# A change to a kernel

A Trainium2 kernel in raw Bass. Each change is traced through the code before it is run; then its result is given, and at the end why.

## The inputs

From the reference program:

~~~python
kernel_name = 'mk_recurrent_d1_jaxref_r8_9f6400'
~~~

The reference program's inputs, by name, type and shape:

~~~text
L0_attn_x: float32 [8, 256, 256]
L0_attn_w_dq: float32 [192, 256]
L0_attn_w_uq: float32 [256, 192]
L0_attn_w_dkv: float32 [64, 256]
L0_attn_w_uk: float32 [256, 64]
L0_attn_w_uv: float32 [256, 64]
L0_attn_w_qr: float32 [1024, 192]
L0_attn_w_kr: float32 [1024, 256]
L0_attn_w_out: float32 [256, 256]
L0_ffn_Wq: float32 [256, 256]
L0_ffn_Wk: float32 [256, 256]
L0_ffn_Wv: float32 [256, 256]
L0_ffn_Wo: float32 [256, 256]
L0_ffn_w_ln1: float32 [256]
L0_ffn_w_ln2: float32 [256]
L0_ffn_Wr: float32 [8, 256]
L0_ffn_Wg: float32 [8, 512, 256]
L0_ffn_Wu: float32 [8, 512, 256]
L0_ffn_Wd: float32 [8, 256, 512]
~~~

## The kernel

This version passes the check below. Parts that the changes do not touch are left out, as marked.

~~~python
from contextlib import ExitStack
import numpy as np
import concourse.bass as bass
from concourse import mybir
F32 = mybir.dt.float32
F32R = mybir.dt.float32r
BF16 = mybir.dt.bfloat16
U32 = mybir.dt.uint32
ALU = mybir.AluOpType
ACT = mybir.ActivationFunctionType
AX = mybir.AxisListType
P = 128
B, S, E = 8, 256, 256
H, D, RD = 16, 16, 64
CQ, CKV = 192, 64
NE, FF = 8, 512
T = B * S
TT = T // P
ET = E // P
HW = RD + D
MROW = HW
G = 4
NG = H // G
PADV = 32
ST = 64
MROW2 = 3 * D
V1 = D
QC, KC, VC = 0, H * HW, 2 * H * HW
Q2C = VC + H * D
V2C = Q2C + 2 * H * D
WC = V2C + H * D
# ... lines 32 to 37 stand in the diff
WG, WU, WD = 0, ET * FF, 2 * ET * FF
WE = WD + IT * E
def wait(engine, semaphore, value):
# ... lines 41 to 47 stand in the diff
            return stack.enter_context(nc.sbuf_tensor(name, shape, dt))
        def sem(name):
            return ctx.enter_context(nc.semaphore(name))
        xn = sb("xn", [P, TT, E])
        s_dram = nc.dram_tensor("mla_branch", (T, E), F32).ap()
        s_view = s_dram.rearrange("(t p) e -> p t e", p=P)
        idf = sb("idf", [P, P])
# ... lines 55 to 62 left out
        early = ExitStack()
        late = ExitStack()
        cos_t = sb("cos_t", [P, ET, HW], F32, early)
        sin_t = sb("sin_t", [P, ET, RD], F32, early)
        wh = sb("wh", [P, ET, WC], F32R, early)
        wl = sb("wl", [P, ET, WC], F32R, early)
        ln1 = sb("ln1", [P, ET], F32, early)
        xb = sb("xb", [P, 2, E], F32, early)
        rb = sb("rb", [P, 2], F32, early)
        xth = sb("xth", [P, ET, S], F32R, early)
        xtl = sb("xtl", [P, ET, S], F32R, early)
        tok = sb("tok", [P, 4, G, P], F32, early)
# ... lines 75 to 86 stand in the diff
        w_uqr_raw = sb("w_uqr_raw", [P, 2, H * HW], F32, prep)
        w_dq_raw = sb("w_dq_raw", [P, 2, E], F32, prep)
        w_dkv_raw = sb("w_dkv_raw", [CKV, E], F32, prep)
        w_ukv_raw = sb("w_ukv_raw", [CKV, 2 * H * D], F32, prep)
# ... lines 91 to 96 stand in the diff
        wo2 = sb("wo2", [P, ET, E], F32, late)
        qt2 = sb("qt2", [P, H, S], F32R, late)
        kt2 = sb("kt2", [P, H // 2, S], F32R, late)
        v2 = sb("v2", [P, 2, H, PADV], F32, late)
        ex = sb("ex", [P, 2 * G, 3 * P], F32, late)
        ov = sb("ov", [P, NG, S], F32, late)
        rec = sb("rec", [P, 2, H], F32, late)
        otk = sb("otk", [P, 2, H, D], F32, late)
# ... lines 105 to 111 stand in the diff
        raw = sb("raw", [P, 2, WE], F32, moe)
        weh = sb("weh", [P, 2, WE], F32R, moe)
        wel = sb("wel", [P, 2, WE], F32R, moe)
        x2h = sb("x2h", [P, ET, T], F32R, moe)
        x2l = sb("x2l", [P, ET, T], F32R, moe)
# ... lines 117 to 134 left out
        ps = [ctx.enter_context(nc.psum_tensor(f"ps{i}", [P, 512], F32)) for i in range(8)]
# ... lines 136 to 138 left out
        s_k = sem("constants_loaded")
        s_x = [sem("x_first_half_loaded"), sem("x_second_half_loaded")]
        cast = sem("masks_cast")
        clear = sem("pads_set")
# ... lines 143 to 159 left out
        roped = sem("rope_products")
# ... lines 161 to 168 left out
        mtr1 = sem("mla_max_transposed")
        mte1 = sem("mla_max_kept")
# ... lines 171 to 176 stand in the diff
        rc1 = sem("mla_reciprocal")
        on1 = sem("mla_heads_normalised")
        fb1 = sem("mla_heads_back")
        of1 = sem("mla_heads_back_kept")
        o1 = sem("mla_out")
# ... lines 182 to 188 stand in the diff
        tr2 = sem("mha_transposed")
        t2e = sem("mha_qk_kept")
        t2o = sem("mha_q_odd_kept")
        m2d = sem("mha_scores")
        mx2 = sem("mha_max")
        mtr2 = sem("mha_max_transposed")
        mte2 = sem("mha_max_kept")
        md2 = sem("mha_max_row")
        st2 = sem("mha_scores_t")
        ex2 = sem("mha_exp")
        pv2 = sem("mha_pv")
        ov2 = sem("mha_heads_kept")
# ... lines 201 to 206 left out
        x2d = sem("ffn_residual")
# ... lines 208 to 237 left out
        fin = sem("result_ready")
        s_out = sem("stored")
# ... lines 240 to 251 stand in the diff
        @block.sync
        def _(sp):
            for dst, src in ((w_dq_raw[0:P, 0, :], w_dq[0:P, :]), (w_dq_raw[0:CQ - P, 1, :], w_dq[P:CQ, :]),
                             (w_uqr_raw[0:P, 0, :], w_uqr[0:P, :]), (w_uqr_raw[0:CQ - P, 1, :], w_uqr[P:CQ, :]),
                             (w_dkv_raw[:, :], w_dkv), (w_ukv_raw[:, :], w_ukv)):
                sp.dma_start(dst, src).then_inc(s_lr, 16)
            for dst, src in ((w_cols_raw[:, :, :], w_cols.rearrange("(m p) n -> p m n", p=P)),
                             (ln1[:, :], w_ln1)):
                sp.dma_start(dst, src).then_inc(s_w, 16)
            for dst, src in ((ln2[:, :], w_ln2),
                             (wr[:, :, :], w_r.rearrange("(m p) n -> p m n", p=P)),
                             (wo1[:, :, :], w_out.rearrange("(m p) e -> p m e", p=P)),
                             (wo2[:, :, :], w_o.rearrange("(m p) e -> p m e", p=P))):
# ... lines 265 to 277 stand in the diff
            with sp.Fori(0, last) as b:
                row1(b)
# ... lines 280 to 283 left out
            def load(e, s):
                sp.dma_start(raw[:, s, :], w_experts[e, :, :]).then_inc(rawd[s], 16)
            sp.wait_ge(pv1, NG * B)
            load(0, 0)
            sp.dma_start(iot[:, :, :], experts_iota).then_inc(iotd, 16)
            load(1, 1)
            store_s(last)
            sp.wait_ge(x2d, B)
            sp.wait_ge(sst, 16 * B)
            sp.dma_start(xr[:, :, :], x.rearrange("(t p) e -> p t e", p=P)).then_inc(xrd, 16)
            sp.dma_start(s_tok[:, :, :], s_view).then_inc(xrd, 16)
            with sp.Fori(0, NE // 2 - 1) as i:
                for s in range(2):
                    sp.wait_ge(weld, 2 * i + s + 1)
                    sp.dma_start(raw[:, s, :],
# ... lines 299 to 301 left out
            for j in range(TT // 4):
                sp.wait_ge(fin, j + 1)
                sp.dma_start(o_v[:, 4 * j:4 * j + 4, :], xr[:, 4 * j:4 * j + 4, :]).then_inc(s_out, 16)
            sp.wait_ge(s_out, 16 * (TT // 4))
        @block.gpsimd
        def _(pool):
            nc.gpsimd.memset(mhalf[:, :], -0.5)
# ... lines 309 to 331 stand in the diff
        def order(step_proj, step_tr, after):
            for i in range(2 * 9 + 2):
# ... lines 334 to 339 left out
        def _(pe):
            def mm(o, a, m, start, stop, **k):
                return nc.tensor.matmul(o, a, m, start=start, stop=stop, skip_group_check=True, **k)
            pe.wait_ge(s_lr, 16 * 6)
            w = 0
            for m in range(ET):
                cols = slice(m * P, (m + 1) * P)
                for c in range(NG + 1):
                    if w >= 8:
                        pe.wait_ge(combl, w - 7)
                    if c < NG:
                        o = ps[w % 8][:, 0:CH]
                        mm(o, w_dq_raw[:, 0, cols], w_uqr_raw[:, 0, c * CH:(c + 1) * CH], True, False)
                        i = mm(o, w_dq_raw[0:CQ - P, 1, cols], w_uqr_raw[0:CQ - P, 1, c * CH:(c + 1) * CH],
# ... lines 354 to 366 left out
            def max_t(b, negm, mx, mtr):
                wait(pe, mx, 16 * b + H)
                for t in range(2):
                    i = nc.tensor.transpose(ps[2][0:H, t * P:(t + 1) * P], negm[:, t, :], idf[:, :])
                i.then_inc(mtr, 1)
            def project_heads(b, ov_, fa, on_, fb, of_, wo, od):
                def to_tokens():
                    wait(pe, ov_, NG * b + NG)
                    for tt in range(2):
                        for g in range(NG):
                            i = nc.tensor.transpose(ps[6 + tt][:, g * P:(g + 1) * P],
                                                    ov[:, g, tt * P:(tt + 1) * P], idf[:, :])
                    i.then_inc(fa, 1)
                def back():
                    wait(pe, on_, b + 1)
                    for e in range(ET):
                        for tt in range(2):
                            a = otk[:, tt, :, :].rearrange("p h c -> p (h c)")[:, e * P:(e + 1) * P]
                            i = nc.tensor.transpose(ps[6][:, (2 * e + tt) * P:(2 * e + tt + 1) * P], a, idf[:, :])
                    i.then_inc(fb, 1)
                def project():
                    wait(pe, of_, b + 1)
                    for tt in range(2):
                        for e in range(ET):
                            i = mm(ps[7][:, tt * E:(tt + 1) * E], otf[:, e, tt * P:(tt + 1) * P], wo[:, e, :],
# ... lines 392 to 394 left out
            def close1(b):
                return project_heads(b, ov1, fa1, on1, fb1, of1, wo1, o1)
# ... lines 397 to 403 stand in the diff
                        i = nc.tensor.transpose(ps[0][:, (2 * e + tt) * P:(2 * e + tt + 1) * P],
                                                xb[:, tt, e * P:(e + 1) * P], idf[:, :])
                i.then_inc(tr0, 1)
            def stage_p1(b, after):
                wait(pe, v2d, b)
                wait(pe, xtld, b + 1)
                def step_proj(i):
                    tt, c = i // 9, i % 9
                    if i >= 2:
# ... lines 413 to 415 left out
                        else:
                            wait(pe, roped, 16 * b + 8 * (j // 9) + j % 9 + 1)
# ... lines 418 to 420 left out
                    else:
                        proj(ps[i % 2][:, 0:H * D], VC, H * D, tt).then_inc(p1d, 1)
                def step_tr(i, n):
                    wait(pe, tokd, 16 * b + n + 1)
                    if n == 0:
                        wait(pe, mte2, b)
                    if n >= 2:
                        wait(pe, qke, 16 * b + n - 1)
                    for j in range(G):
                        t = nc.tensor.transpose(ps[2 + n % 2][:, j * P:(j + 1) * P], tok[:, n % 4, j, :],
                                                idf[:, :])
                    t.then_inc(tr1, 1)
                order(step_proj, step_tr, after)
            def project_qk2(b, tt):
# ... lines 435 to 441 stand in the diff
                proj(ps[1][:, 0:H * D], V2C, H * D, 0)
                proj(ps[1][:, H * D:2 * H * D], V2C, H * D, 1).then_inc(p2d, 1)
            def stage_p2(b, after):
                max_t(b, negm1, mx1, mtr1)
# ... lines 446 to 461 stand in the diff
                for t in range(2):
                    mm(o[:, t * S:(t + 1) * S], q[:, t * P:(t + 1) * P], k, True, False)
                    i = mm(o[:, 3 * P * t:3 * P * t + P], idb[:, :], maskb[:, 0, :], False, True)
# ... lines 465 to 477 left out
            def max2(b):
                def head(h):
                    if h == 0:
                        wait(pe, t2e, 8 * b + 8)
                        wait(pe, t2o, 4 * b + 4)
                    if h >= 2:
# ... lines 484 to 493 stand in the diff
                        wait(pe, ov_, NG * b + g - 1)
                    for k, (o0, e0, n) in enumerate(((0, P, S), (P, 0, P))):
                        for j in range(G):
                            h = G * g + j
                            i = mm(ps[6 + g % 2][PADV * j:PADV * (j + 1), o0:o0 + n], v[:, k, h, :],
                                   ex[:, h % (2 * G), e0:e0 + n], k == 0, k == 1, tile_position=(0, PADV * j))
                    i.then_inc(pv, 1)
                for h in range(H):
                    if h >= 2:
                        wait(pe, ex_, 16 * b + h - 1)
                    scores_t(h, ps[4 + h % 2]).then_inc(st, 1)
                    max_head(h)
                    if h >= G and h % G == G - 1:
                        values(h // G - 1)
# ... lines 508 to 517 stand in the diff
                mm(o[:, 2 * P:4 * P], kt2[:, h // 2, 0:P], qt2[:, h, :], True, False)
                return mm(o[:, 2 * P:3 * P], idb[:, :], maskb[:, 1, :], False, True)
            def stage_t1(b, after):
                def before_h0():
# ... lines 522 to 542 stand in the diff
                    to_tokens, back, project = close2(b - 1)
                    after2 = {0: to_tokens, 5: back}
# ... lines 545 to 549 left out
                if more:
                    to_tokens, back, project = close1(b)
                    stage_p1(b + 1, {0: lambda: max_t(b, negm2, mx2, mtr2), 1: to_tokens, 4: back, 7: project,
                                     17: lambda: project_qk2(b + 1, 0)})
                    stage_t2(b, max1(b + 1), next_mha(b + 1))
                else:
                    max_t(b, negm2, mx2, mtr2)
                    closing = dict(zip((0, 3, 5), close1(b)))
# ... lines 558 to 565 left out
                return ps[t % 4] if t < EARLY else ps[6 + t % 2]
            def route_transpose(t):
# ... lines 568 to 574 stand in the diff
                for e in range(ET):
                    i = nc.tensor.transpose(route_bank(t)[:, e * P:(e + 1) * P], xb2[:, t % 2, e * P:(e + 1) * P],
                                            idf[:, :])
                i.then_inc(tr3, 1)
            def route_logits(t):
                wait(pe, ytd, t + 1)
                for e in range(ET):
                    i = mm(route_bank(t)[:, E:E + NE], yt[:, t % 2, e, :], wr[:, e, :], e == 0, e == ET - 1)
                i.then_inc(lgd, 1)
            transpose_x(0)
            stage_p1(0, {17: lambda: project_qk2(0, 0)})
# ... lines 586 to 589 left out
            with pe.Fori(1, last) as b:
# ... lines 591 to 615 left out
            def expert(e, s, first, final):
# ... lines 617 to 632 left out
                with pe.Fori(1 if first else 0, NC - 1) as c:
# ... lines 634 to 642 left out
            with pe.Fori(1, NE // 2 - 1) as i:
# ... lines 644 to 648 left out
        def _(act):
            def copy(o, a):
                return nc.scalar.activation(o, a, ACT.Copy)
            for j in range(2):
# ... lines 653 to 659 stand in the diff
                for c in range(NG + 1):
                    w = (NG + 1) * m + c
                    act.wait_ge(comb, w + 1)
                    o = ps[w % 8]
                    if c < NG:
                        copy(wh[:, m, QC + c * CH:QC + (c + 1) * CH], o[:, 0:CH]).then_inc(combh, 1)
                    else:
                        copy(wh[:, m, KC:VC].rearrange("p (h c) -> p h c", h=H)[:, :, RD:HW],
                             o[:, 0:H * D].rearrange("p (h c) -> p h c", h=H))
                        copy(wh[:, m, VC:VC + H * D], o[:, H * D:2 * H * D]).then_inc(combh, 1)
            products_high(0)
            act.wait_ge(s_w, 16 * 2)
            for m in range(ET):
                copy(rope_part(wh, m), w_cols_raw[:, m, 0:H * RD].rearrange("p (h c) -> p h c", h=H)).then_inc(wfh, 1)
            products_high(1)
# ... lines 675 to 687 stand in the diff
            def rounded(b, g):
                wait(act, qke, 16 * b + 10 + 2 * (g // 2))
                wait(act, m1d, 16 * b + 2 * max(g - 1, 0))
                copy(kr[:, g % 2, :, :], kt[:, 2 * g:2 * g + 2, :]).then_inc(rkd, 1)
            def x_high(b):
                wait(act, tr0, b + 1)
                wait(act, p2d, 3 * b)
# ... lines 695 to 701 stand in the diff
                    if i % 9 == 8:
                        wait(act, p1d, 18 * b + i + 1)
                        copy(v1[:, i // 9, :, 0:D],
                             ps[i % 2][:, 0:H * D].rearrange("p (h c) -> p h c", h=H)).then_inc(v1d, 1)
                def step_tr(i, n):
                    wait(act, tr1, 16 * b + n + 1)
                    g, tt = n % 8 // 2, n // 8
# ... lines 709 to 720 stand in the diff
                for tt in range(2):
                    i = nc.scalar.activation(v2[:, tt, :, 0:D],
                                             ps[1][:, tt * H * D:(tt + 1) * H * D].rearrange("p (h c) -> p h c", h=H),
# ... lines 724 to 740 stand in the diff
                def keep(g):
                    if g == 0:
                        fa_before()
                    wait(act, pv, NG * b + g + 1)
                    copy(ov[:, g, :], ps[6 + g % 2][:, 0:S]).then_inc(ov_, 1)
                for h in range(H):
                    g = h // G
                    wait(act, st, 16 * b + h + 1)
                    if h % G == 0 and g >= 2:
                        wait(act, pv, NG * b + g - 1)
                    nc.scalar.activation(ex[:, h % (2 * G), :], ps[4 + h % 2][:, P:4 * P], ACT.Exp,
                                         scale=scale).then_inc(ex_, 1)
                    if h in (9, 13):
                        keep((h - 9) // G)
# ... lines 755 to 757 left out
            act.wait_ge(clear, 2)
            def batch(b, first, more):
# ... lines 760 to 763 left out
                exps(b, st1, ex1, pv1, ov1, lambda: wait(act, pv2, NG * b), lambda: wait(act, fa2, b),
                     float(HW) ** -0.5, after)
# ... lines 766 to 776 stand in the diff
                        keep_back(b, fb1, of1, o1)
                    after[3] = scaled3
                exps(b, st2, ex2, pv2, ov2, lambda: wait(act, pv1, NG * b + NG), lambda: wait(act, fa1, b + 1),
                     float(D) ** -0.5, after)
                if not more:
                    keep_back(b, fb2, of2, o2)
            def scaled(t):
# ... lines 784 to 787 left out
                for e in range(ET):
                    a = nc.scalar.activation(yt[:, t % 2, e, :], o[:, e * P:(e + 1) * P], ACT.Copy,
                                             scale=ln2[:, e:e + 1])
                a.then_inc(ytd, 1)
# ... lines 792 to 801 stand in the diff
            batch(last, False, False)
# ... lines 803 to 817 left out
            with act.Fori(2, NE * NC) as n:
# ... lines 819 to 824 left out
        def _(dve):
            def copy(o, a):
                return nc.vector.tensor_copy(o, a)
            def minus(o, a, b):
                return nc.vector.tensor_tensor(o, a, b.bitcast(F32), ALU.subtract)
# ... lines 830 to 841 left out
            def products_low(m):
                for c in range(NG + 1):
# ... lines 844 to 846 left out
                    if c < NG:
                        cs = slice(QC + c * CH, QC + (c + 1) * CH)
                        minus(wl[:, m, cs], o[:, 0:CH], wh[:, m, cs]).then_inc(combl, 1)
                    else:
# ... lines 851 to 853 left out
                        minus(wl[:, m, cs], o[:, H * D:2 * H * D], wh[:, m, cs]).then_inc(combl, 1)
            products_low(0)
            dve.wait_ge(powd, 1)
            nc.vector.tensor_tensor(msq[:, :], mv[:, :, 1], rstd[:, :], ALU.mult).then_inc(msd, 1)
            dve.wait_ge(msd, 1)
            nc.vector.tensor_tensor(msq[:, :], msq[:, :], rstd[:, :], ALU.mult).then_inc(msd, 1)
# ... lines 860 to 868 left out
            def mha_weights_low():
                for m in range(ET):
                    dve.wait_ge(wfh, ET + m + 1)
                    nc.vector.scalar_tensor_tensor(out=wl[:, m, Q2C:WC], in0=w_cols_raw[:, m, H * RD:],
                                                   scalar=ln1[:, m:m + 1], in1=wh[:, m, Q2C:WC].bitcast(F32),
                                                   op0=ALU.mult, op1=ALU.subtract).then_inc(wdone, 1)
            def copy_batch(b):
                wait(dve, tr0, b)
                copy(xb[:, :, :], xn[:, bass.ds(2 * b, 2), :]).then_inc(xbd, 1)
            def copy_rms1(b):
                wait(dve, v2d, b)
                copy(rb[:, :], rms1[:, bass.ds(2 * b, 2)]).then_inc(rbd, 1)
# ... lines 881 to 897 left out
            def keep_s(b):
                wait(dve, sst, 16 * b)
                copy(s_b[:, :, :].rearrange("p t e -> p (t e)"), ps[7][:, :]).then_inc(sd, 1)
            def keep_x2(b):
                a = xn[:, bass.ds(2 * b, 2), :]
                nc.vector.tensor_tensor(a, ps[7][:, :].rearrange("p (t e) -> p t e", t=2), a, ALU.add).then_inc(x2d, 1)
# ... lines 904 to 911 left out
            def stage_p1(b, after):
                for n in range(16):
# ... lines 914 to 918 left out
                    a = ps[i % 2][:, 0:CH].rearrange("p (h c) -> p h c", h=G)
                    nc.vector.tensor_tensor(tok[:, n % 4, :, 0:HW], a,
                                            cos_t[:, tt:tt + 1, :].broadcast_to([P, G, HW]), ALU.mult)
                    sw = a[:, :, 0:RD].rearrange("p h (s d) -> p h s d", s=2)[:, :, ::-1, :]
                    sn = sin_t[:, tt:tt + 1, :].broadcast_to([P, G, RD]).rearrange("p h (s d) -> p h s d", s=2)
                    nc.vector.tensor_tensor(swp[:, n % 2, :, :].rearrange("p h (s d) -> p h s d", s=2), sw, sn,
                                            ALU.mult).then_inc(roped, 1)
                    after.get(n, lambda: None)()
            def rounded(b, g):
                wait(dve, qke, 16 * b + 9 + 2 * (g // 2))
                wait(dve, m1d, 16 * b + 2 * max(g - 1, 0))
                copy(qr[:, g % 2, :, :], qt[:, 2 * g:2 * g + 2, :]).then_inc(rrd, 1)
            def stage_m1(b, after):
                wait(dve, mtr1, b)
                for h in range(H):
                    if h % 2 == 0 and 2 <= h < H - 2:
# ... lines 935 to 945 stand in the diff
                nc.vector.tensor_reduce(negm[:, 0, col:col + 1], o[:, 0:P], AX.X, ALU.max, negate=True)
# ... lines 947 to 978 stand in the diff
                if not more:
# ... lines 980 to 985 left out
                if more:
# ... lines 987 to 993 stand in the diff
                    scale_tokens(0)
# ... lines 995 to 1003 left out
            def stats_x2(b):
                dve.wait_ge(x2d, b + 1)
# ... lines 1006 to 1008 left out
            def mean_squares2(k):
# ... lines 1010 to 1014 left out
                nc.vector.tensor_tensor(msq[:, t], mv[:, t, 0], mv[:, t, 0], ALU.mult).then_inc(ms2, 1)
# ... lines 1016 to 1018 left out
            def scale_tokens(t):
                wait(dve, rm2, 1 if t < EARLY else 2)
                wait(dve, tr3, t - 1)
                nc.vector.tensor_scalar(xb2[:, t % 2, :], xn[:, t, :], rstd[:, t:t + 1], None,
                                        ALU.mult).then_inc(xb2d, 1)
            def keep_columns(t):
                wait(dve, ytd, t + 1)
                cs = slice(t * P, (t + 1) * P)
                copy(x2h[:, :, cs], yt[:, t % 2, :, :]).then_inc(x2hd, 1)
                wait(dve, x2hd, t + 1)
                minus(x2l[:, :, cs], yt[:, t % 2, :, :], x2h[:, :, cs]).then_inc(x2ld, 1)
            def keep_logits(t):
                wait(dve, lgd, t + 1)
# ... lines 1032 to 1037 stand in the diff
            mha_weights_low()
            later = {n: lambda n=n: normalised(n + 2).then_inc(xnd, 1) for n in range(TT - 2)}
            stage_p1(0, {**later, TT - 2: lambda: rounded(0, 0), TT - 1: lambda: rounded(0, 1)})
# ... lines 1041 to 1047 stand in the diff
            batch(last, False, False)
            PIECES = 4
            def split_piece(e, s, k):
                cs = slice(k * WE // PIECES, (k + 1) * WE // PIECES)
# ... lines 1052 to 1054 left out
                copy(weh[:, s, cs], raw[:, s, cs]).then_inc(wehd, 1)
                wait(dve, wehd, PIECES * e + k + 1)
                i = minus(wel[:, s, cs], raw[:, s, cs], weh[:, s, cs])
# ... lines 1058 to 1065 left out
            def gates():
                dve.wait_ge(top, 2 * TT)
                nc.vector.tensor_tensor(gate[:, 0, :], mx[:, :, 1], mx[:, :, 0], ALU.subtract).then_inc(gch, 1)
# ... lines 1069 to 1075 left out
                nc.vector.tensor_tensor(gate[:, 3, :], gate[:, 1, :], gate[:, 2, :], ALU.mult).then_inc(gch, 1)
                dve.wait_ge(gch, 4)
                dve.wait_ge(iotd, 16)
                for j in range(2):
                    nc.vector.tensor_tensor(pick[:, j, :, :], iot[:, :, :],
                                            ixf[:, :, j:j + 1].broadcast_to([P, TT, NE]), ALU.is_equal).then_inc(gch, 1)
                    dve.wait_ge(gch, 5 + 2 * j)
                    nc.vector.tensor_tensor(pick[:, j, :, :], pick[:, j, :, :],
                                            gate[:, 2 + j, :].unsqueeze(2).broadcast_to([P, TT, NE]),
                                            ALU.mult).then_inc(gch, 1)
# ... lines 1086 to 1089 left out
            def product(n, it):
                dve.wait_ge(ud, n + 1)
                dve.wait_ge(sgd, n + 1)
                nc.vector.tensor_tensor(hf[:, it % 2, :], ps[2 + it % 2][:, :], sg[:, it % 2, :],
                                        ALU.mult).then_inc(hfd, 1)
                dve.wait_ge(hfd, n + 1)
                copy(hh[:, it % 2, :], hf[:, it % 2, :]).then_inc(hhd, 1)
                dve.wait_ge(hhd, n + 1)
                minus(hl[:, it % 2, :], hf[:, it % 2, :], hh[:, it % 2, :]).then_inc(hld, 1)
            def add_y(e, c):
                dve.wait_ge(dd, 16 * e + 4 * c + 4)
                for t in range(TC // P):
                    a = xn[:, bass.ds(4 * c + t, 1), :].rearrange("p o e -> p (o e)")
                    w_ = cw[:, bass.ds(e, 1), bass.ds(4 * c + t, 1)].rearrange("p a b -> p (a b)")
                    i = nc.vector.scalar_tensor_tensor(out=a, in0=ps[4 + t // 2][:, (t % 2) * E:(t % 2 + 1) * E],
                                                       scalar=w_, in1=a, op0=ALU.mult, op1=ALU.add)
                i.then_inc(yd, 1)
            def expert(e, s, first, final):
                def chunk(c, n, between):
                    for it in range(1, IT):
                        product(n + it, it)
# ... lines 1111 to 1118 stand in the diff
                    with dve.Fori(c0 + 1, NC) as c:
                        chunk(c, 16 * e + 4 * c, lambda k: None)
                else:
                    with dve.Fori(0, NC - 1) as c:
# ... lines 1123 to 1155 left out
            for j in range(TT // 4):
                t = slice(4 * j, 4 * j + 4)
                dve.wait_ge(gld, j + 1)
                nc.vector.tensor_tensor(s_tok[:, t, :], s_tok[:, t, :], gl[:, :, :], ALU.mult).then_inc(mud, 1)
                dve.wait_ge(mud, j + 1)
                nc.vector.tensor_tensor(xr[:, t, :], xr[:, t, :], s_tok[:, t, :], ALU.add).then_inc(fin, 1)
def laid_out(f):
    a = {k: np.asarray(v) for k, v in f.items()}
    dt = np.float32
    def per_head(w, rows):
        return w.reshape(H, rows, w.shape[1])
    w_uqr = np.concatenate([per_head(a["L0_attn_w_qr"], RD), per_head(a["L0_attn_w_uq"], D)], 1).reshape(H * HW, CQ).T
    w_ukv = np.concatenate([a["L0_attn_w_uk"], a["L0_attn_w_uv"]], 0).T
    w_cols = np.concatenate([a["L0_attn_w_kr"], a["L0_ffn_Wq"], a["L0_ffn_Wk"], a["L0_ffn_Wv"]], 0).T
    def lhs(w):
        return w.T.reshape(ET, P, FF).transpose(1, 0, 2).reshape(P, ET * FF)
    experts = np.stack([np.concatenate([
        lhs(a["L0_ffn_Wg"][e]), lhs(a["L0_ffn_Wu"][e]),
        a["L0_ffn_Wd"][e].T.reshape(IT, P, E).transpose(1, 0, 2).reshape(P, IT * E)], 1) for e in range(NE)])
    pos = np.arange(S, dtype=dt)
    inv = (1.0 / 10000.0 ** (np.arange(0, RD, 2, dtype=dt) / RD)).astype(dt)
    ang = (pos[:, None] * inv[None, :]).astype(dt)
    c, s = np.cos(ang), np.sin(ang)
    cosines = np.concatenate([c, c, np.ones((S, D), dt)], 1).reshape(2, P, HW).transpose(1, 0, 2)
# ... lines 1180 to 1186 stand in the diff
        w_dkv=a["L0_attn_w_dkv"], w_ukv=w_ukv, w_out=a["L0_attn_w_out"].T, w_o=a["L0_ffn_Wo"].T,
        w_ln1=a["L0_ffn_w_ln1"].reshape(ET, P).T, w_ln2=a["L0_ffn_w_ln2"].reshape(ET, P).T,
        w_r=a["L0_ffn_Wr"].T, w_experts=experts, **{k: v.astype(dt) for k, v in consts.items()})
    return {k: np.ascontiguousarray(v) for k, v in r.items()}
def kernel(**inputs):
# ... lines 1192 to 1197 left out
    out = nc.dram_tensor("out_0", (T, E), F32, kind="ExternalOutput").ap()
    build(nc, out=out, **args)
    r = run_bass_kernel_spmd(nc, [{f"in_{k}": v for k, v in arrays.items()}], core_ids=[0])
    return r.results[0]["out_0"].reshape(B, S, E)
~~~

## The check

Each version is built for the chip and then run in the instruction-level simulator with its race detector on. The run must end, and the outputs must be finite and agree with the reference within bounds. A version can fail by a data race, a semaphore race, a deadlock, NaN or inf, wrong values, a read of memory that it has not written, or a refusal by the build. The simulator fills memory that was never written with NaN and refuses most reads of bytes that still belong to an earlier tile.

## Change 1, to the kernel above

~~~diff
--- before.py
+++ after.py
@@ -32,6 +32,7 @@
 CH = G * HW
 EPS = 1e-5
 BIG = -1e30
+BOUND = 1e30
 IT = FF // P
 TC = 512
 NC = T // TC
@@ -41,7 +42,7 @@
     if not isinstance(value, int) or value > 0:
         engine.wait_ge(semaphore, value)
 def build(nc, x, w_cols, w_dq, w_uqr, w_dkv, w_ukv, w_out, w_o, w_ln1, w_ln2, w_r, w_experts,
-          cosines, sines, ident, mask, mask_t, experts_iota, out):
+          cosines, sines, ident, mask, mask_t, seen_t, experts_iota, out):
     ctx = ExitStack()
     with ctx:
         def sb(name, shape, dt=F32, stack=ctx):
@@ -75,12 +76,10 @@
         swp = sb("swp", [P, 2, G, RD], F32, early)
         qr = sb("qr", [P, 2, 2, S], F32R, early)
         kr = sb("kr", [P, 2, 2, S], F32R, early)
-        y2 = sb("y2", [P, 2, H, D], F32, early)
-        qs = sb("qs", [P, H, ST], F32R, early)
-        ks = sb("ks", [P, H, ST], F32R, early)
+        qs = sb("qs", [P, 2, H, ST], F32R, early)
+        ks = sb("ks", [P, 2, H, ST], F32R, early)
         v1 = sb("v1", [P, 2, H, PADV], F32, early)
         negm1 = sb("negm1", [P, 2, H], F32, early)
-        mt1 = sb("mt1", [H, S], F32, early)
         prep = ExitStack()
         mask_f = sb("mask_f", [P, 2, P], F32, prep)
         w_cols_raw = sb("w_cols_raw", [P, ET, H * RD + 3 * E], F32, prep)
@@ -91,6 +90,7 @@
         prep.close()
         qt = sb("qt", [P, H, S], F32, early)
         kt = sb("kt", [P, H, S], F32, early)
+        seen = sb("seen", [P, 1, P], F32, late)
         idb = sb("idb", [P, P], BF16, late)
         maskb = sb("maskb", [P, 2, P], BF16, late)
         wo1 = sb("wo1", [P, ET, E], F32, late)
@@ -105,7 +105,7 @@
         otf = sb("otf", [P, ET, S], F32, late)
         s_b = sb("s_b", [P, 2, E], F32, late)
         negm2 = sb("negm2", [P, 2, H], F32, late)
-        mt2 = sb("mt2", [H, S], F32R, late)
+        mt = sb("mt", [H, S], F32R, late)
         late.close()
         early.close()
         moe = ExitStack()
@@ -171,6 +171,7 @@
         md1 = sem("mla_max_row")
         st1 = sem("mla_scores_t")
         ex1 = sem("mla_exp")
+        exm1 = sem("mla_exp_masked")
         pv1 = sem("mla_pv")
         ov1 = sem("mla_heads_kept")
         fa1 = sem("mla_heads_to_tokens")
@@ -182,7 +183,6 @@
         sd = sem("mla_out_kept")
         sst = sem("mla_out_stored")
         p2d = sem("mha_projected")
-        y2d = sem("mha_qk_scaled")
         v2d = sem("mha_v_kept")
         hi2 = sem("mha_qk_high")
         s2d = sem("mha_qk_stacked")
@@ -240,12 +240,13 @@
         last = B - 1
         N_DIRECT = 2 * ET
         N_COMB = ET * (NG + 1)
-        SPLIT_Q, SPLIT_K = 3, 7
         EARLY = TT - 2
         ROUTED = (slice(0, EARLY), slice(EARLY, TT))
         def normalised(t):
             return nc.vector.tensor_scalar(xn[:, t, :], xn[:, t, :], mv[:, t, 0:1], rstd[:, t:t + 1],
                                            ALU.subtract, ALU.mult)
+        def bank2(u):
+            return ps[(3, 2, 0)[u % 3]]
         def rope_part(w, m):
             return w[:, m, KC:VC].rearrange("p (h c) -> p h c", h=H)[:, :, 0:RD]
         block = ctx.enter_context(nc.Block())
@@ -265,13 +266,13 @@
                 sp.dma_start(dst, src).then_inc(s_c, 16)
             def row1(b):
                 sp.wait_ge(mte1, b + 1)
-                sp.dma_start(qt[MROW:MROW + 1, :, :], mt1[:, :]).then_inc(md1, 16)
+                sp.dma_start(qt[MROW:MROW + 1, :, :], mt[:, :].bitcast(F32)).then_inc(md1, 16)
             def row2(b):
                 sp.wait_ge(mte2, b + 1)
                 for e in range(2):
                     r = ST * e + MROW2
                     sp.dma_start(qt2[r:r + 1, e:H:2, :].bitcast(F32),
-                                 mt2[e * H // 2:(e + 1) * H // 2, :].bitcast(F32)).then_inc(md2, 16)
+                                 mt[e * H // 2:(e + 1) * H // 2, :].bitcast(F32)).then_inc(md2, 16)
             def store_s(b):
                 sp.wait_ge(sd, b + 1)
                 sp.dma_start(s_view[:, bass.ds(2 * b, 2), :], s_b[:, :, :]).then_inc(sst, 16)
@@ -309,23 +310,26 @@
             nc.gpsimd.memset(tok[:, :, :, RD:P], 0.0)
             nc.gpsimd.memset(v1[:, :, :, :], 0.0)
             nc.gpsimd.memset(v2[:, :, :, :], 0.0)
-            nc.gpsimd.memset(ks[:, :, :].bitcast(F32), 0.0)
-            nc.gpsimd.memset(qs[:, :, :].bitcast(F32), 0.0).then_inc(clear, 1)
+            nc.gpsimd.memset(ks[:, :, :, :].bitcast(F32), 0.0)
+            nc.gpsimd.memset(qs[:, :, :, :].bitcast(F32), 0.0).then_inc(clear, 1)
             pool.wait_ge(clear, 1)
             nc.gpsimd.memset(v1[:, :, :, V1:V1 + 1], 1.0)
             nc.gpsimd.memset(v2[:, :, :, V1:V1 + 1], 1.0)
             nc.gpsimd.memset(tok[:, 1:4:2, :, MROW:MROW + 1], 1.0)
-            nc.gpsimd.memset(ks[:, :, MROW2:MROW2 + 1].bitcast(F32), 1.0)
+            nc.gpsimd.memset(ks[:, :, :, MROW2:MROW2 + 1].bitcast(F32), 1.0)
             nc.gpsimd.memset(qt2[:, :, :].bitcast(F32), 0.0).then_inc(clear, 1)
             pool.wait_ge(st_b, TT + 1)
             nc.gpsimd.tensor_tensor(rstd[:, :], msq[:, :], mhalf[:, :], ALU.pow).then_inc(powd, 1)
             pool.wait_ge(msd, 3)
             nc.gpsimd.tensor_tensor(rms1[:, :], msq[:, :], mhalf[:, :], ALU.pow).then_inc(rmd, 1)
-            with pool.Fori(0, B) as b:
+            def rope_sums(b):
                 for n in range(2 * 2 * NG):
-                    pool.wait_ge(roped, 16 * b + n + 1)
+                    wait(pool, roped, 16 * b + n + 1)
                     t = tok[:, n % 4, :, 0:RD]
                     nc.gpsimd.tensor_tensor(t, t, swp[:, n % 2, :, :], ALU.add).then_inc(tokd, 1)
+            rope_sums(0)
+            with pool.Fori(1, B) as b:
+                rope_sums(b)
             for k, t in enumerate(ROUTED):
                 pool.wait_ge(ms2, 2 * k + 2)
                 nc.gpsimd.tensor_tensor(rstd[:, t], msq[:, t], mhalf[:, t], ALU.pow).then_inc(rm2, 1)
@@ -397,7 +401,7 @@
             def close2(b):
                 return project_heads(b, ov2, fa2, on2, fb2, of2, wo2, o2)
             def transpose_x(b):
-                wait(pe, y2d, 2 * b)
+                wait(pe, t2e, 8 * b)
                 wait(pe, xbd, b + 1)
                 for e in range(ET):
                     for tt in range(2):
@@ -435,7 +439,7 @@
                 if tt == 0:
                     wait(pe, roped, 16 * b + 16)
                 else:
-                    wait(pe, y2d, 2 * b + 1)
+                    wait(pe, s2d, 4 * b + 2)
                 proj(ps[0][:, :], Q2C, 2 * H * D, tt).then_inc(p2d, 1)
             def project_v2(b):
                 wait(pe, v1d, 2 * b + 2)
@@ -446,16 +450,16 @@
                 for u in range(8):
                     if u == 1:
                         wait(pe, mte1, b + 1)
-                    if u % 2 == 0:
-                        wait(pe, s2d, 4 * b + u // 2 + 1)
-                    if u >= 2:
-                        wait(pe, t2e, 8 * b + u - 1)
-                        if (u - 2) % 4 < 2:
-                            wait(pe, t2o, 4 * b + 2 * ((u - 2) // 4) + u % 2 + 1)
-                    a = (qs, ks)[u % 4 // 2][:, :, :].rearrange("p h c -> p (h c)").bitcast(F32)
+                    if u % 4 == 0:
+                        wait(pe, s2d, 4 * b + u // 2 + 2)
+                    if u >= 3:
+                        wait(pe, t2e, 8 * b + u - 2)
+                        if (u - 3) % 2 == 0:
+                            wait(pe, t2o, 4 * b + (u - 3) // 2 + 1)
+                    a = (qs, ks)[u % 2][:, u // 4, :, :].rearrange("p h c -> p (h c)").bitcast(F32)
                     for j in range(4):
-                        p0 = (4 * (u % 2) + j) * P
-                        i = nc.tensor.transpose(ps[3 - u % 2][:, j * P:(j + 1) * P], a[:, p0:p0 + P], idf[:, :])
+                        p0 = (4 * (u // 2 % 2) + j) * P
+                        i = nc.tensor.transpose(bank2(u)[:, j * P:(j + 1) * P], a[:, p0:p0 + P], idf[:, :])
                     i.then_inc(tr2, 1)
                     after.get(u, lambda: None)()
             def raw_scores(o, q, k):
@@ -484,10 +488,10 @@
                         wait(pe, mx2, 16 * b + h - 1)
                     raw_scores(ps[2 + h % 2], qt2[:, h, :], kt2[:, h // 2, :]).then_inc(m2d, 1)
                 return head
-            def heads(b, scores_t, st, ex_, pv, ov_, v, before_h0, before_pv0, max_head, after):
+            def heads(b, scores_t, st, ex_, exm, pv, ov_, v, before_h0, before_pv0, max_head, after):
                 before_h0()
                 def values(g):
-                    wait(pe, ex_, 16 * b + G * (g + 1))
+                    wait(pe, exm, 16 * b + G * (g + 1))
                     if g == 0:
                         before_pv0()
                     if g >= 2:
@@ -508,10 +512,8 @@
                     after.get(h, lambda: None)()
                 values(NG - 1)
             def scores1(h, o):
-                mm(o[:, P:2 * P], kt[:, h, P:S], qt[:, h, P:S], True, False)
-                mm(o[:, P:2 * P], idb[:, :], maskb[:, 1, :], False, True)
-                mm(o[:, 2 * P:4 * P], kt[:, h, 0:P], qt[:, h, :], True, False)
-                return mm(o[:, 2 * P:3 * P], idb[:, :], maskb[:, 1, :], False, True)
+                mm(o[:, P:2 * P], kt[:, h, P:S], qt[:, h, P:S], True, True)
+                return mm(o[:, 2 * P:4 * P], kt[:, h, 0:P], qt[:, h, :], True, True)
             def scores2(h, o):
                 mm(o[:, 0:2 * P], kt2[:, h // 2, P:S], qt2[:, h, :], True, False)
                 mm(o[:, P:2 * P], idb[:, :], maskb[:, 1, :], False, True)
@@ -522,21 +524,21 @@
                     wait(pe, ex2, 16 * b)
                     wait(pe, md1, 16 * b + 16)
                     wait(pe, v1d, 2 * b + 2)
-                heads(b, scores1, st1, ex1, pv1, ov1, v1, before_h0, lambda: wait(pe, x2d, b), max2(b), after)
+                heads(b, scores1, st1, ex1, exm1, pv1, ov1, v1, before_h0, lambda: wait(pe, x2d, b), max2(b), after)
             def stage_t2(b, max_head, after):
                 def before_h0():
                     wait(pe, ex1, 16 * b + 16)
                     wait(pe, md2, 32 * b + 32)
                     wait(pe, v2d, b + 1)
-                heads(b, scores2, st2, ex2, pv2, ov2, v2, before_h0, lambda: wait(pe, sd, b + 1), max_head, after)
+                heads(b, scores2, st2, ex2, ex2, pv2, ov2, v2, before_h0, lambda: wait(pe, sd, b + 1), max_head, after)
             pe.wait_ge(s_c, 16 * 4)
-            pe.wait_ge(s_k, 16 * 5)
+            pe.wait_ge(s_k, 16 * 6)
             pe.wait_ge(clear, 2)
             pe.wait_ge(cast, 2)
             pe.wait_ge(combl, N_COMB)
             pe.wait_ge(wdone, ET)
             def next_mha(b):
-                return {2: lambda: project_v2(b), 6: lambda: project_qk2(b, 1)}
+                return {2: lambda: project_v2(b), 5: lambda: project_qk2(b, 1)}
             def batch(b, first, more):
                 after2, after1 = {}, {}
                 if not first:
@@ -568,7 +570,7 @@
                 wait(pe, xb2d, t + 1)
                 if t == 0:
                     wait(pe, mte2, B)
-                    wait(pe, y2d, 2 * B)
+                    wait(pe, t2e, 8 * B)
                     wait(pe, v2d, B)
                 if t < EARLY:
                     wait(pe, lgk, t - 3)
@@ -653,7 +655,7 @@
                 t = slice(TT // 2 * j, TT // 2 * (j + 1))
                 act.dma_start(xn[:, t, :], x.rearrange("(t p) e -> p t e", p=P)[:, t, :]).then_inc(s_x[j], 16)
                 if j == 0:
-                    for dst, src in ((idf[:, :], ident), (mask_f[:, 0, :], mask), (mask_f[:, 1, :], mask_t),
+                    for dst, src in ((idf[:, :], ident), (mask_f[:, 0, :], mask), (mask_f[:, 1, :], mask_t), (seen[:, 0, :], seen_t),
                                      (cos_t[:, :, :], cosines), (sin_t[:, :, :], sines)):
                         act.dma_start(dst, src).then_inc(s_k, 16)
             def products_high(m):
@@ -675,13 +677,17 @@
             for m in range(ET):
                 nc.scalar.activation(wh[:, m, Q2C:WC], w_cols_raw[:, m, H * RD:], ACT.Copy,
                                      scale=ln1[:, m:m + 1]).then_inc(wfh, 1)
-            act.wait_ge(s_k, 16 * 5)
+            act.wait_ge(s_k, 16 * 6)
             copy(idb[:, :], idf[:, :]).then_inc(cast, 1)
             copy(maskb[:, :, :], mask_f[:, :, :]).then_inc(cast, 1)
-            def max_t(b, mt, mtr, md, mte, k):
-                wait(act, mtr, b + 1)
-                wait(act, md, k * b)
-                copy(mt[:, :], ps[2][0:H, 0:S]).then_inc(mte, 1)
+            def max_t1(b):
+                wait(act, mtr1, b + 1)
+                wait(act, md2, 32 * b)
+                copy(mt[:, :].bitcast(F32), ps[2][0:H, 0:S]).then_inc(mte1, 1)
+            def max_t2(b):
+                wait(act, mtr2, b + 1)
+                wait(act, md1, 16 * b + 16)
+                copy(mt[:, :], ps[2][0:H, 0:S]).then_inc(mte2, 1)
             def keep_back(b, fb, of_, od):
                 wait(act, fb, b + 1)
                 copy(otf[:, :, :].rearrange("p e t -> p (e t)"), ps[6][:, :]).then_inc(of_, 1)
@@ -695,7 +701,7 @@
                 copy(xth[:, :, :].rearrange("p e t -> p (e t)"), ps[0][:, :]).then_inc(xthd, 1)
             def stage_p1(b, after):
                 if not isinstance(b, int) or b > 0:
-                    max_t(b - 1, mt2, mtr2, md2, mte2, 32)
+                    max_t2(b - 1)
                 wait(act, st1, 16 * b)
                 wait(act, pv1, NG * b)
                 def step_proj(i):
@@ -709,12 +715,13 @@
                     copy((qt, kt)[n % 2][:, G * g:G * (g + 1), tt * P:(tt + 1) * P],
                          ps[2 + n % 2][:, :].rearrange("p (h t) -> p h t", h=G)).then_inc(qke, 1)
                 order(step_proj, step_tr, after)
-            def scale_qk2(b, tt):
+            def qk2_high(b, tt):
                 wait(act, rbd, b + 1)
                 wait(act, p2d, 3 * b + 1 + 2 * tt)
-                wait(act, s2d, 4 * b + 2 * tt)
-                nc.scalar.activation(y2[:, :, :, :].rearrange("p a h c -> p (a h c)"), ps[0][:, :],
-                                     ACT.Copy, scale=rb[:, tt:tt + 1]).then_inc(y2d, 1)
+                for a, o in enumerate((qs, ks)):
+                    nc.scalar.activation(o[:, tt, :, 0:D],
+                                         ps[0][:, a * H * D:(a + 1) * H * D].rearrange("p (h c) -> p h c", h=H),
+                                         ACT.Copy, scale=rb[:, tt:tt + 1]).then_inc(hi2, 1)
             def keep_v2(b):
                 wait(act, p2d, 3 * b + 2)
                 wait(act, pv2, NG * b)
@@ -724,17 +731,17 @@
                                              ACT.Copy, scale=rb[:, tt:tt + 1])
                 i.then_inc(v2d, 1)
             def stage_p2(b, after):
-                max_t(b, mt1, mtr1, md1, mte1, 16)
+                max_t1(b)
                 wait(act, st2, 16 * b)
                 for u in range(8):
                     wait(act, tr2, 8 * b + u + 1)
                     t = slice(u // 4 * P, (u // 4 + 1) * P)
-                    a = ps[3 - u % 2][:, :].rearrange("p (h t) -> p h t", h=4)
-                    if u % 4 < 2:
-                        h0 = 8 * (u % 2)
+                    a = bank2(u)[:, :].rearrange("p (h t) -> p h t", h=4)
+                    if u % 2 == 0:
+                        h0 = 8 * (u // 2 % 2)
                         copy(qt2[0:ST, h0:h0 + 8:2, t], a[0:ST, :, :]).then_inc(t2e, 1)
                     else:
-                        copy(kt2[:, 4 * (u % 2):4 * (u % 2) + 4, t], a).then_inc(t2e, 1)
+                        copy(kt2[:, 4 * (u // 2 % 2):4 * (u // 2 % 2) + 4, t], a).then_inc(t2e, 1)
                     after.get(u, lambda: None)()
             def exps(b, st, ex_, pv, ov_, pv_before, fa_before, scale, after):
                 pv_before()
@@ -766,11 +773,11 @@
                 if more:
                     stage_p1(b + 1, {4: lambda: keep_back(b, fb1, of1, o1), 14: lambda: rounded(b + 1, 0),
                                      16: lambda: rounded(b + 1, 1)})
-                    scale_qk2(b + 1, 0)
+                    qk2_high(b + 1, 0)
                     after = {h: lambda h=h: rounded(b + 1, h // 2 + 1) for h in range(2, H - 2, 2)}
-                    after[SPLIT_K + 2] = lambda: scale_qk2(b + 1, 1)
+                    after[7] = lambda: qk2_high(b + 1, 1)
                 else:
-                    max_t(b, mt2, mtr2, md2, mte2, 32)
+                    max_t2(b)
                     after = {h: lambda h=h: scaled(h) for h in range(EARLY)}
                     def scaled3():
                         scaled(3)
@@ -792,10 +799,11 @@
             x_high(0)
             act.wait_ge(wdone, N_DIRECT)
             stage_p1(0, {14: lambda: rounded(0, 0), 16: lambda: rounded(0, 1)})
-            scale_qk2(0, 0)
+            qk2_high(0, 0)
             for g in range(2, H // 2):
                 rounded(0, g)
-            scale_qk2(0, 1)
+                if g == 5:
+                    qk2_high(0, 1)
             batch(0, True, True)
             with act.Fori(1, last) as b:
                 batch(b, False, True)
@@ -935,11 +943,21 @@
                         rounded(b, h // 2 + 1)
                     maxima(b, h, h, negm1, m1d, mx1)
                     after.get(h, lambda: None)()
+            def splits(b):
+                return {1: lambda: split2(b, 0, 0), 3: lambda: split2(b, 0, 1),
+                        9: lambda: split2(b, 1, 0), 11: lambda: split2(b, 1, 1)}
+            def causal(b, h):
+                wait(dve, ex1, 16 * b + h + 1)
+                a = ex[:, h % (2 * G), 0:2 * P].rearrange("p (a q) -> p a q", a=2)
+                nc.vector.tensor_tensor(a, a, seen[:, 0:1, :].broadcast_to([P, 2, P]), ALU.min).then_inc(exm1, 1)
             def stage_m2(b, after):
                 wait(dve, mtr2, b)
                 for h in range(H):
                     maxima(b, h, (h % 2) * (H // 2) + h // 2, negm2, m2d, mx2)
+                    if h > 0:
+                        causal(b, h - 1)
                     after.get(h, lambda: None)()
+                causal(b, H - 1)
             def maxima(b, h, col, negm, md, mx):
                 wait(dve, md, 16 * b + h + 1)
                 o = ps[2 + h % 2]
@@ -947,32 +965,29 @@
                 nc.vector.tensor_reduce(negm[:, 1, col:col + 1], o[:, S:2 * S], AX.X, ALU.max,
                                         negate=True).then_inc(mx, 1)
             def split2(b, tt, a):
-                n = 4 * b + 2 * tt + a + 1
-                wait(dve, y2d, 2 * b + tt + 1)
-                wait(dve, tr2, 8 * b + 2 * (a + 1) * tt)
-                o, y = (qs, ks)[a], y2[:, a, :, :]
-                copies, low = (((0, 1), 2), ((0, 2), 1))[a]
-                for c in copies:
-                    i = copy(o[:, :, c * D:(c + 1) * D], y)
-                i.then_inc(hi2, 1)
-                wait(dve, hi2, n)
-                minus(o[:, :, low * D:(low + 1) * D], y, o[:, :, 0:D]).then_inc(s2d, 1)
-            def odd_heads(b, u):
-                wait(dve, tr2, 8 * b + u + 1)
-                t = slice(u // 4 * P, (u // 4 + 1) * P)
-                h0 = 8 * (u % 2)
+                wait(dve, hi2, 4 * b + 2 * tt + 2)
+                o = (qs, ks)[a][:, tt, :, :]
+                again, low = ((1, 2), (2, 1))[a]
+                copy(o[:, :, again * D:(again + 1) * D], o[:, :, 0:D])
+                nc.vector.scalar_tensor_tensor(
+                    out=o[:, :, low * D:(low + 1) * D],
+                    in0=ps[0][:, a * H * D:(a + 1) * H * D].rearrange("p (h c) -> p h c", h=H),
+                    scalar=rb[:, tt:tt + 1], in1=o[:, :, 0:D].bitcast(F32),
+                    op0=ALU.mult, op1=ALU.subtract).then_inc(s2d, 1)
+            def odd_heads(b, i):
+                wait(dve, tr2, 8 * b + 2 * i + 1)
+                t = slice(i // 2 * P, (i // 2 + 1) * P)
+                h0 = 8 * (i % 2)
                 copy(qt2[ST:P, h0 + 1:h0 + 8:2, t],
-                     ps[3 - u % 2][ST:P, :].rearrange("p (h t) -> p h t", h=4)).then_inc(t2o, 1)
+                     bank2(2 * i)[ST:P, :].rearrange("p (h t) -> p h t", h=4)).then_inc(t2o, 1)
             def batch(b, first, more):
                 normalise, kept = ((lambda: None),) * 2 if first else close2(b - 1)
                 wait(dve, st2, 16 * b)
                 odd_heads(b, 0)
                 odd_heads(b, 1)
-                split2(b, 1, 0)
                 normalise()
-                split2(b, 1, 1)
-                odd_heads(b, 4)
-                odd_heads(b, 5)
+                odd_heads(b, 2)
+                odd_heads(b, 3)
                 after = {2: kept}
                 if not first:
                     after[4] = lambda: stats_x2(b - 1)
@@ -987,7 +1002,7 @@
                     normalise, kept = close1(b)
                     stage_p1(b + 1, {1: normalise, 7: kept, 12: lambda: rounded(b + 1, 0),
                                      14: lambda: rounded(b + 1, 1)})
-                    stage_m1(b + 1, {SPLIT_Q: lambda: split2(b + 1, 0, 0), SPLIT_K: lambda: split2(b + 1, 0, 1)})
+                    stage_m1(b + 1, splits(b + 1))
                 else:
                     dve.wait_ge(pv1, NG * B)
                     normalise, kept = close1(b)
@@ -1032,6 +1047,7 @@
                 o = ps[t % 4] if t < EARLY else ps[6 + t % 2]
                 copy(lg[:, t, :], o[:, E:E + NE]).then_inc(lgk, 1)
             dve.wait_ge(xnd, 2)
+            dve.wait_ge(s_k, 16 * 6)
             dve.wait_ge(clear, 2)
             copy_batch(0)
             x_low(0)
@@ -1041,7 +1057,7 @@
             dve.wait_ge(rmd, 1)
             copy_rms1(0)
             dve.wait_ge(xnd, TT)
-            stage_m1(0, {SPLIT_Q: lambda: split2(0, 0, 0), SPLIT_K: lambda: split2(0, 0, 1)})
+            stage_m1(0, splits(0))
             batch(0, True, True)
             with dve.Fori(1, last) as b:
                 batch(b, False, True)
@@ -1111,8 +1127,8 @@
                         between(it - 1)
                     if not (final and isinstance(c, int)):
                         product(n + IT, 0)
+                    add_y(e, c)
                     between(IT - 1)
-                    add_y(e, c)
                 if not final:
                     c0 = 1 if first else 0
                     chunk(c0, 16 * e + 4 * c0, lambda k: split_piece(e + 1, 1 - s, k))
@@ -1180,7 +1196,7 @@
     sines = np.concatenate([-s, s], 1).reshape(2, P, RD).transpose(1, 0, 2)
     i = np.arange(P)
     mask = np.where(i[None, :] > i[:, None], BIG, 0.0)
-    consts = dict(cosines=cosines, sines=sines, ident=np.eye(P), mask=mask, mask_t=mask.T,
+    consts = dict(cosines=cosines, sines=sines, ident=np.eye(P), mask=mask, mask_t=mask.T, seen_t=np.where(i[:, None] > i[None, :], 0.0, BOUND),
                   experts_iota=np.broadcast_to(np.arange(NE), (P, TT, NE)))
     r = dict(
         x=a["L0_attn_x"].reshape(T, E), w_cols=w_cols, w_dq=a["L0_attn_w_dq"], w_uqr=w_uqr,
~~~

### Trace

1. The hunks, in order.
- Constants: `BOUND` is added, and a `seen_t` input.
- SBUF: `y2`, `mt1` and `mt2` go. `qs`/`ks` get a token-tile axis, and one `mt` and `seen` come in.
- Semaphores: `exm1` is new, `y2d` goes. `bank2(u)` picks banks 3, 2, 0.
- SP: `row1`/`row2` read `mt`.
- Pool: memsets cover 4-D `qs`/`ks`, and the first rope batch is peeled.
- PE: `transpose_x`, `project_qk2`, `stage_p2`, `heads`, `scores1`, the `s_k` count, `next_mha` (6 to 5), and the routing wait.
- ACT: `seen` is loaded; `max_t1`/`max_t2`, `qk2_high`, `stage_p2`, and its call points.
- DVE: `splits`, `causal`, `split2`, `odd_heads`, `batch`, an `s_k` wait, and `add_y` before `between(IT - 1)`.

2. Space. Early through `kt`, in bytes: 640+512+28672+28672+8+2048+8+2048+2048+8192+2048+4096+4096+8192+8192+4096+128+16384+16384 = 136464. Late: 512+256+512+2048+2048+16384+8192+4096+12288+4096+128+2048+2048+2048+128+1024 = 57856. With `xn` 16384 and `idf` 512 the sum is 211216. The SBUF page gives about 208 KiB, so about 1,600 bytes remain for the omitted lines 55 to 62 and padding. Growth is 5632. The small statistics arrays plausibly fit, but this stays a residual risk.

3. `seen` is loaded at the very start. Does it lie over `prep`? `prep` holds 1024+14336+10240+2048+1024+2048 = 30720 bytes, and `qt` plus `kt` take 32768 from the same base. `seen` therefore starts 2048 bytes above the end of `prep`. Six DMAs now increment `s_k`, and PE, ACT and DVE all wait for 96, the full total. This closes.

4. Mask algebra. `ex` takes `ps[...][:, P:4 * P]`: block 0 is keys 128..255 with queries 128..255, and block 1 is keys 0..127 with queries 0..127. Both are diagonal. `seen_t` has key on the partition and is 0 where key > query, else 1e30. The min on `0:2 * P` zeroes just the future keys; block 2 needs no mask. An exp that overflowed would be clipped, but `ex` itself would briefly hold inf. With scale 80^-0.5 that needs a raw gap near 790, which normalised inputs make improbable. `scores1` keeps two disjoint start=True products, neither of which accumulates later.

5. Who orders `ex`? ACT increments `ex1`; `causal` waits `16 * b + h + 1` and increments `exm1`. `values(g)` waits exm 16b+4(g+1). ACT rewrites slot 0 at h=8 after pv 4b+1, which follows exm 4. The MHA pass begins after pv1 4b+4, and the next MLA pass after pv2. Ordered.

6. Can `causal` stall the heads? PE h=7 needs exm 4: `causal(3)` follows `maxima(4)`, issued already. PE h=11 needs exm 8, after maxima 8. The end needs 16, given by the trailing `causal(b, H - 1)`. ACT h=8 needs values(0), issued at PE h=7. DVE's `after` at h now needs exp h-1 rather than h-2. Callbacks in lines 545 to 549 and 760 to 763 are left out, so no cycle can be shown through them.

7. `qk2_high` and `split2`. ACT makes two increments of `hi2` per tile, 4 per batch. `split2(b,0,*)` waits 4b+2 and `split2(b,1,*)` waits 4b+4, so both ACT reads of bank 0 end before DVE reads it. Layouts are [hi, hi, lo] for q and [hi, lo, hi] for k, as before. The first DVE copy has no increment, but the second instruction reads only `0:D`, written by ACT; the vector queue is strict FIFO and the second's increment trails both. Its operands are one PSUM tensor, one SBUF tensor and one SBUF scalar, and a PSUM tensor with an SBUF one is within the PSUM page's limit of one PSUM tensor input. `rb` is ready because ACT waited `rbd` before `hi2`.

8. Reuse of `qs[:, 0]` next batch. ACT has waited `tr2` up to 8b+8 in `stage_p2`, past every transpose. DVE follows through `hi2`. The column of ones is set for both tiles, and ACT and DVE wait `clear` 2 first.

9. Projection timing. `p2d` goes 3b+1, 3b+2, 3b+3. PE at h=5 waits s2d 4b+2, supplied by DVE after h=1 and h=3. ACT after h=7 waits p2d 3b+3, issued at PE h=5. DVE after h=9 waits hi2 4b+4. In the first batch ACT reaches g=5 after m1d 8, then the high copy; heads 8 and 9 need only group 4, so `split2(0,1,0)` is reachable.

10. Banks in `stage_p2`: u=0..7 use 3,2,0,3,2,0,3,2. u=2 overwrites bank 0, yet only s2d 4b+2 is waited there. Is tile 1 still being split from it? `max_t` first waits mx1 16b+16, whose last increment follows `splits` at 9 and 11 on DVE. Closed by `wait(pe, mx, 16 * b + H)`. u=3, 5, 7 wait t2o 4b+1, +2, +3 for u=0, 2, 4; even u are queries, so that matches. u=1 waits mte1 for bank 2. ACT reads partitions 0..63 and DVE 64..127 of one bank, different quadrants, which the PSUM page measures as clean.

11. After it: `max2` head 0 waits t2e 8b+8 and t2o 4b+4. `transpose_x(b+1)` waits t2e 8b+8, and bank 0's odd query read was covered by u=5. DVE order is odd 0, odd 1, `normalise`, odd 2, odd 3; PE `back` after u=5 needs `normalise`, which needs only u=2's transpose and `to_tokens`. No cycle. `transpose_x` is called in omitted lines; a call before u=7 would be bad.

12. Shared `mt`. `max_t1(b)` waits md2 32b, two DMAs times 16 per batch. `max_t2(b)` waits md1 16b+16. Each waits a full count, so the earlier row has been read. Types agree by bitcast.

13. Expert overlay: late buffers rise by 5632 bytes. `x2h` covers 73728..90112 and `x2l` to 106496, over the end of `swp`, `qr`, `kr`, `qs`, `ks`, `v1`, `negm1` and the head of `qt`, all dead after the last pv1, for which DVE waits. The tiles in lines 117 to 134 are left out.

14. `add_y` before `between(IT - 1)`: it waits dd of the current chunk, whose products are all done. The split piece belongs to the next expert and touches other tensors. The final and first special chunks are partly unseen; no printed dependency breaks.

15. The peeled pool loop gives counts 1..16, then 16b+n+1, unchanged. The riskiest new access is u=2 into bank 0, closed by the mx1 wait. Remaining doubts are space and the unseen overlays and callbacks. The forecast is a pass.

Verdict before the run: it passes the check (chance of passing: 77 in 100).

### Result

The version passed the check.

## Why change 1 passed

A near version failed with a data race:

~~~text
PsumBankConflict: PSUM bank conflict (core 0): DVE READ(ps0) and the earlier Activation READ(ps0) both use PSUM bank 0, partitions 0-31, and nothing orders them: the earlier instruction is Activation instruction #49 and engine DVE is only synchronized with Activation instructions through #48.
Prior Instruction I-4683 : ACT Activation out=[dt.float32r@ks_set:[[2048, 128], [64, 16], [1, 16]]] in=[dt.float32@ps0_set+256:[[512, 128], [1, 256]], 0, dt.float32@rb_set:[[2, 128], [1, 1]], 0] func=ActivationFunctionType.Copy  update:S[mha_qk_high]++1
[cut]
~~~

From that version to this one:

~~~diff
--- before.py
+++ after.py
@@ -966,5 +966,5 @@
                                         negate=True).then_inc(mx, 1)
             def split2(b, tt, a):
-                wait(dve, hi2, 4 * b + 2 * tt + a + 1)
+                wait(dve, hi2, 4 * b + 2 * tt + 2)
                 o = (qs, ks)[a][:, tt, :, :]
                 again, low = ((1, 2), (2, 1))[a]
~~~

The easiest place to break was bank 0 when `qk2_high` hands it to `split2`. ACT reads the bank twice per token tile: first for `qs`, then, in `ps[0][:, a * H * D:(a + 1) * H * D]`, for `ks`. Each read increments `hi2`. The low part on DVE now reads the same bank again, in `scalar_tensor_tensor`.

`wait(dve, hi2, 4 * b + 2 * tt + 2)` makes even the `qs` split wait for both ACT reads of its tile.

The near version waited `4 * b + 2 * tt + a + 1`. For `a` = 0 that is one increment short: the `qs` copy is done, but the `ks` copy may still be reading. The message shows this: the prior instruction is the ACT copy into `ks` from `ps0_set+256`, and DVE is synchronised only through #48, not #49. The DVE instruction is cut; it is likely the `scalar_tensor_tensor` of a `qs` split.

The columns are disjoint and both accesses are reads, but the PSUM page's rule goes by bank and 32-partition quadrant, read against read included. The page measures this as `PSUM_COLLISION` with wrong data, so the near version could harm a chip run (not run there).

Reuse of bank 0 at u=2 is held by `wait(pe, mx, 16 * b + H)`, whose last increment follows all four splits on DVE.

The trace in hindsight. The forecast was right. Step 7 decided it: the waits of 4b+2 and 4b+4 end both ACT reads of bank 0 before DVE reads it, which is exactly what the near version lacked. Step 10 closed the later reuse through `mx1`. The recount gives 136464 + 57856 + 16384 + 512 = 211216 bytes, and growth of 5632. The result settles the space doubt of step 2 for the build. It also settles, for the checker, the unseen callbacks in step 6, the omitted `transpose_x` calls in step 11, the overlays in step 13 and the special chunks in step 14; those parts rested on left-out lines. Step 4's claim that overflow is improbable rested on a guess about inputs.

To carry over. When a change makes a second engine read a PSUM bank that another engine reads in several instructions, check that the wait counts the last of those reads, not just the one that produced the needed operand. Disjoint columns do not separate two engines in one bank and quadrant.
